# A change to a kernel

A Trainium2 kernel in raw Bass. Each change is traced through the code before it is run; then its result is given, and at the end why.

## The inputs

From the reference program:

~~~python
kernel_name = 'mk_pixart_seq_d4_seqx_r8_9d4382'
~~~

The reference program's inputs, by name, type and shape:

~~~text
x: float32 [16, 56, 128]
cond_1024: float32 [16, 128]
ctx_1024: float32 [16, 1500, 128]
L0_xcond_ln_gamma: float32 [128]
L0_xcond_ln_beta: float32 [128]
L0_xcond_Wq: float32 [128, 128]
L0_xcond_Wk: float32 [128, 128]
L0_xcond_Wv: float32 [128, 128]
L0_xcond_router_W: float32 [384, 3]
L0_xcond_router_b: float32 [3]
L0_xcond_e_w1: float32 [3, 384, 256]
L0_xcond_e_b1: float32 [3, 256]
L0_xcond_e_w2: float32 [3, 256, 128]
L0_xcond_e_b2: float32 [3, 128]
L0_xcond_gate_w1: float32 [384, 128]
L0_xcond_gate_b1: float32 [128]
L0_xcond_gate_w2: float32 [128, 128]
L0_xcond_gate_b2: float32 [128]
L0_xcond_out_w: float32 [128, 128]
L0_xcond_out_b: float32 [128]
L1_xcond_Wq: float32 [128, 128]
L1_xcond_bq: float32 [128]
L1_xcond_Wkv: float32 [128, 256]
L1_xcond_bkv: float32 [256]
L1_xcond_Wp: float32 [128, 128]
L1_xcond_bp: float32 [128]
L1_xcond_Wss_q: float32 [128, 256]
L1_xcond_bss_q: float32 [256]
L1_xcond_Wss_kv: float32 [128, 256]
L1_xcond_bss_kv: float32 [256]
L2_xcond_W_mod: float32 [128, 768]
L2_xcond_b_mod: float32 [768]
L2_xcond_W_qkv: float32 [128, 384]
L2_xcond_b_qkv: float32 [384]
L2_xcond_W_proj: float32 [128, 128]
L2_xcond_b_proj: float32 [128]
L2_xcond_W_qc: float32 [128, 128]
L2_xcond_b_qc: float32 [128]
L2_xcond_W_kvc: float32 [128, 256]
L2_xcond_b_kvc: float32 [256]
L2_xcond_W_cproj: float32 [128, 128]
L2_xcond_b_cproj: float32 [128]
L2_xcond_W_mlp1: float32 [128, 512]
L2_xcond_b_mlp1: float32 [512]
L2_xcond_W_mlp2: float32 [512, 128]
L2_xcond_b_mlp2: float32 [128]
L3_xcond_ln1_g: float32 [128]
L3_xcond_ln1_b: float32 [128]
L3_xcond_aff1_w: float32 [128, 256]
L3_xcond_aff1_b: float32 [256]
L3_xcond_ln2_g: float32 [128]
L3_xcond_ln2_b: float32 [128]
L3_xcond_aff2_w: float32 [128, 256]
L3_xcond_aff2_b: float32 [256]
L3_xcond_sa_qw: float32 [128, 128]
L3_xcond_sa_qb: float32 [128]
L3_xcond_sa_kw: float32 [128, 128]
L3_xcond_sa_kb: float32 [128]
L3_xcond_sa_vw: float32 [128, 128]
L3_xcond_sa_vb: float32 [128]
L3_xcond_sa_ow: float32 [128, 128]
L3_xcond_sa_ob: float32 [128]
L3_xcond_ca_qw: float32 [128, 128]
L3_xcond_ca_qb: float32 [128]
L3_xcond_ca_kw: float32 [128, 128]
L3_xcond_ca_kb: float32 [128]
L3_xcond_ca_vw: float32 [128, 128]
L3_xcond_ca_vb: float32 [128]
L3_xcond_ca_ow: float32 [128, 128]
L3_xcond_ca_ob: float32 [128]
L3_xcond_ffn_w1: float32 [128, 512]
L3_xcond_ffn_b1: float32 [512]
L3_xcond_ffn_w2: float32 [512, 128]
L3_xcond_ffn_b2: float32 [128]
~~~

## The kernel

This version passes the check below. Parts that the changes do not touch are left out, as marked.

~~~python
from collections import namedtuple
from contextlib import ExitStack
import concourse.bass as bass
from concourse import mybir
F32 = mybir.dt.float32
F16 = mybir.dt.float16
ALU = mybir.AluOpType
ACT = mybir.ActivationFunctionType
AX = mybir.AxisListType
B, T, D = 16, 56, 128
S = 1500
C = 12
KC = S // C
NT = 3
TC = C // NT
TK = S // NT
# ... lines 17 to 39 left out
CTX_BANK, MOD_BANK = 6, 5
CHAIN_BANK, SV_BANK, SELF_PV = 7, 6, D
CX_ROWS = ((0, 112), (112, KC))
LOADED = 16 * len(CX_ROWS)
HB = B // 2
# ... lines 45 to 80 left out
NM = 14
NORM = [("mean",), ("var",), ("spread",)]
def norm(k):
    return [(kind[0], k) for kind in NORM]
HIDDEN = [("hid", j) for j in range(DFF // D)]
QK = [("q", 0), ("k", 0)]
CHAINS = {
    ("entry", 1): norm(1) + [("cq", 0)],
    ("cross", 1): [("out", 0)] + norm(2) + QK,
    ("self", 2): [("out", 0)] + norm(3) + [("cq", 0)],
    ("cross", 2): [("out", 0)] + norm(4) + HIDDEN + [("ffn", 0)] + norm(5) + QK,
    ("self", 3): [("out", 0), ("cq", 0)],
    ("cross", 3): [("out", 0)] + norm(6) + HIDDEN + [("ffn", 0), ("rows", 0)],
# ... lines 94 to 99 left out
def chain_steps():
    steps, count = {}, dict(step_ready=0, step_done=0, step_done_act=0, step_fed=0, step_fed_act=0, step_root=0)
# ... lines 102 to 104 left out
    for stage, layer, u in CHAIN_ORDER:
        chain, was = [], None
        for kind, arg in CHAINS[stage, layer]:
# ... lines 108 to 110 left out
            elif kind in ("spread", "q") or kind == "out" or (kind, arg) == ("hid", 0) or (kind, layer) == ("cq", 1):
                fed = counted("step_fed")
            elif kind == "mean" and ((was == "out" and stage == "self") or (was == "ffn" and layer == 2)):
# ... lines 114 to 144 left out
def build(nc, x, cond, ctx, w, out, layers=4):
    with ExitStack() as stack:
        sems = {}
        def sem(name):
            if name not in sems:
                sems[name] = stack.enter_context(nc.semaphore(name))
            return sems[name]
        def sb(name, shape, dt=F32):
            return stack.enter_context(nc.sbuf_tensor(name, shape, dt))
        PS = stack.enter_context(nc.psum_tensor("PS", [128, 8, 512], F32))
        W = {}
# ... lines 156 to 158 left out
        for name in FIRST_WEIGHTS:
            W[name] = first_w[:, at:at + w[name].shape[1]].unsqueeze(1)
            at += w[name].shape[1]
        for name in WEIGHTS:
            if name not in FIRST_WEIGHTS:
                rows, cols = w[name].shape
                W[name] = sb(name, [128, rows // 128, cols])
        w1 = sb("w1", [128, E, 3, 2 * D])
        w2 = sb("w2", [128, E, 2, D])
# ... lines 168 to 190 left out
        to_dims = sb("to_dims", [128, 2, D])
        to_sums = sb("to_sums", [128, 2, D])
        parity = sb("parity", [PW, 2])
        pair_mask = sb("pair_mask", [PW, 2, D])
        eps = sb("eps", [128, 2])
        wkT = sb("wkT", [128, D])
        cond_sb = sb("cond_sb", [B, D])
        condT = sb("condT", [128, B])
        silu_t = sb("silu_t", [128, B])
        siluT = sb("siluT", [128, B])
        mod = sb("mod", [128, NM, B])
        X = sb("X", [128, R])
        A_first = sb("A_first", [128, 4, R])
# ... lines 204 to 210 stand in the diff
        cx0 += [v_sb[:, p, :, :, :].rearrange("p c r w -> p (c r w)")[:, 0:C * D].rearrange("p (c d) -> p c d", c=C)
                for p in range(2)]
        xrows = cxT[0:PW, 0:RT * D].rearrange("p (k d) -> p k d", k=RT)
        mean_all = sb("mean_all", [KC, B, C])
        var_all = sb("var_all", [KC, B, C])
        std_all = sb("std_all", [KC, B, C])
        rstd_all = sb("rstd_all", [KC, 2, B, C])
        stats = sb("stats", [KC, C, 6])
        aggr = sb("aggr", [KC, C, 2])
        norm_b = sb("norm_b", [KC, 2, 2, C])
        mod_b = sb("mod_b", [128, 2, 2])
        k_full = sb("k_full", [128, 2, S])
        k_hi = sb("k_hi", [128, S], F16)
        k_lo = sb("k_lo", [128, S], F16)
        k_st = sb("k_st", [128, 2, QUAD, S], F16)
# ... lines 226 to 229 left out
        k_dram = nc.dram_tensor("k_dram", [2 * QUAD, 2 * DH, len(PARTS), S], F16).ap()
        q_dram = nc.dram_tensor("q_dram", [2 * QUAD, 2 * DH, len(PARTS), B, PW], F16).ap()
# ... lines 232 to 237 left out
        probs = q_parts[0:KC, 0:RING * R].rearrange("p (n r) -> p n r", n=RING)
        q_split = sb("q_split", [128, 2, HB * PW], F16)
        qh, ql = [q_split[:, k, :].rearrange("p (b h t) -> p b h t", b=HB, h=2) for k in range(2)]
        qk_b = sb("qk_b", [128, 2, T])
        p0 = A_first[0:T, :, :].rearrange("p k r -> p (k r)")[:, 0:2 * S].rearrange("p (a s) -> p a s", a=2)
        pT0 = probs[0:KC, 0, 0:C * T]
# ... lines 244 to 251 left out
        v2_b = A[0][0:PW, 0:4 * D].rearrange("p (a s d) -> p a s d", a=2, s=2)
# ... lines 253 to 257 left out
        out_rows = [t[0:PW, 0:RT // 2 * D].rearrange("p (k d) -> p k d", d=D) for t in A[7:9]]
        s_mx = sb("s_mx", [T, NH])
        def ge(eng, name, value=1):
            if not (isinstance(value, int) and value <= 0):
                eng.wait_ge(sem(name), value)
# ... lines 263 to 267 left out
        def ahead(misc, steps, bank):
            for b, k in steps:
                misc((b, 0, b), k, bank)
# ... lines 271 to 299 left out
        def hspread(k, u):
            return mod[:, k, HB * u:HB * u + HB].unsqueeze(2).to_broadcast([128, HB, T])
        def by_batch(t):
            return t[:, :].rearrange("p (b t) -> p b t", b=B)
        def spread(k):
            return mod[:, k, :].unsqueeze(2).to_broadcast([128, B, T])
# ... lines 306 to 320 stand in the diff
            1: (W["L1_xcond_Wq"][:, 0, :], col("L1_xcond_bq")),
            2: (W["L2_xcond_W_qc"][:, 0, :], col("L2_xcond_b_qc")),
            3: (W["L3_xcond_ca_qw"][:, 0, :], col("L3_xcond_ca_qb")),
        }
        def cq_input(layer, u):
            return {1: hcols(A[4], u), 2: xh_h, 3: hcols(X, u)}[layer]
        SELF = {
            2: (0, [W["L2_xcond_W_qkv"][:, 0, k * D:(k + 1) * D] for k in range(3)],
                [col("L2_xcond_b_qkv", k) for k in range(3)],
                W["L2_xcond_W_proj"][:, 0, :], col("L2_xcond_b_proj")),
            3: (1, [W[f"L3_xcond_sa_{k}w"][:, 0, :] for k in "qkv"],
                [col(f"L3_xcond_sa_{k}b") for k in "qkv"],
                W["L3_xcond_sa_ow"][:, 0, :], col("L3_xcond_sa_ob")),
# ... lines 334 to 348 left out
        def _(sp):
            sp.dma_start(xrows[:, :, :], x.rearrange("b t d -> (b t) d").rearrange("(k p) d -> p k d", p=PW))\
              .then_inc(sem("x_loaded"), 16)
            sp.dma_start(cond_sb[:, :], cond).then_inc(sem("cond_loaded"), 16)
            vector_loads(sp, VECTORS[0::2], "vec_loaded")
            sp.dma_start(router_b[:, :], w["L0_xcond_router_b"].rearrange("(o e) -> o e", o=1).to_broadcast([128, E]))\
              .then_inc(sem("vec_loaded"), 16)
            def store_rows(u):
                ge(sp, *STEPS["cross", 3, u][-1].done)
                sp.dma_start(out.rearrange("b t d -> (b t) d")[u * HR:(u + 1) * HR].rearrange("(k p) d -> p k d", p=PW),
                             out_rows[u]).then_inc(sem("stored"), 16)
            for layer in range(layers):
                n0 = B * (layer - 1)
                def fetch(dst, b, signal):
                    rows = ctx[bass.ds(b, 1)].rearrange("o (p c) d -> (o p) c d", p=KC)
                    for lo, hi in CX_ROWS:
# ... lines 365 to 370 stand in the diff
                    else:
                        ge(sp, "cxT_ready", NT * (n0 + b - 1))
                    fetch(cx[:, p, :, :], b, f"cx_loaded{p}")
                def load0(b, r):
                    ge(sp, "ev_ready", b - 3)
                    ge(sp, "bn_done", b - 3)
                    fetch(cx0[r], b, f"cx0_loaded{r}")
                if layer == 0:
                    for b in range(4):
                        load0(b, b)
                    for name in WEIGHTS:
                        if name not in FIRST_WEIGHTS:
                            sp.dma_start(W[name][:, :, :], w[name].rearrange("(k p) n -> p k n", p=128))\
                              .then_inc(sem("w_loaded"), 16)
                    for e in range(E):
                        sp.dma_start(w1[:, e, :, :], w["L0_xcond_e_w1"][e].rearrange("(k p) n -> p k n", p=128))\
                          .then_inc(sem("w_loaded"), 16)
                        sp.dma_start(w2[:, e, :, :], w["L0_xcond_e_w2"][e].rearrange("(k p) n -> p k n", p=128))\
                          .then_inc(sem("w_loaded"), 16)
                    sp.wait_ge(sem("consts"), 7)
                    for a in range(2):
# ... lines 392 to 399 stand in the diff
                    n = n0 + b
                    ge_known(sp, (f"k_stacked{t}", STACKED * n), ("k_lo_done", NT * n + t + 1))
                    for j, part in enumerate(PARTS):
                        src = (k_hi, k_lo)[part]
                        sp.dma_start(k_dram[:, :, j, TK * t:TK * t + TK], src[:, TK * t:TK * t + TK])\
                          .then_inc(sem(f"k_out{t}"), 16)
                def k_in(batch, t):
                    b, i, p = batch
                    n = n0 + b
                    free = 0 if isinstance(b, int) and b < 2 else 2 * C * (n - 2) + 2 * TC * (t + 1)
                    ge_known(sp, ("scores_ready", free), (f"k_out{t}", WRITTEN * (n + 1)))
                    for a in range(2):
                        sp.dma_start(k_st[64 * a + 2:64 * a + ROWS, p, :, TK * t:TK * t + TK],
                                     k_dram[QUAD * a:QUAD * a + QUAD, :, :, TK * t:TK * t + TK]
                                     .rearrange("k d j s -> (d j) k s")).then_inc(sem(f"k_stacked{t}"), 16)
                def q_out(u):
                    ge(sp, "q_split", 2 * (layer - 1) + u + 1)
                    for j, part in enumerate(Q_PART_OF):
                        src = (qh, ql)[part]
                        sp.dma_start(q_dram[:, :, j, HB * u:HB * u + HB, :], src.rearrange("p b h t -> p b (h t)"))\
                          .then_inc(sem("q_out"), 16)
                def q_stack(u, rows=(0, 1)):
                    lo, hi = HB * u, HB * u + HB
                    sp.wait_ge(sem("q_out"), WRITTEN * (2 * (layer - 1) + u + 1))
                    for a in rows:
                        sp.dma_start(q_all[64 * a + 2:64 * a + ROWS, :, lo:hi, :].rearrange("p k b n -> p k (b n)"),
                                     q_dram[QUAD * a:QUAD * a + QUAD, :, :, lo:hi, :]
                                     .rearrange("k d j b n -> (d j) k (b n)")).then_inc(sem("q_stacked"), 16)
                def q_ready(u):
                    sp.wait_ge(sem("q_stacked"), STACKED * (2 * (layer - 1) + u + 1))
                def q_for(batch, dst, name):
                    b, i, p = batch
                    sp.dma_start(dst[0:64 + ROWS, p, :, :], q_all[0:64 + ROWS, :, bass.ds(b, 1), :].rearrange("p k o n -> p k (o n)"))\
                      .then_inc(sem(f"{name}{p}"), 16)
                def q_scores(batch):
                    ge(sp, "scores_ready", 2 * C * (n0 + batch[0] - 1))
                    q_for(batch, q_st, "q_loaded")
                def q_max(batch):
                    ge(sp, "max_ready", UNITS * (n0 + batch[0] - 1))
                    q_for(batch, q_mx, "q_mx_loaded")
# ... lines 440 to 446 stand in the diff
                    load((0, 0, 0))
                    load((1, 0, 1))
                    keys_first(0)
                    if layer == 1:
                        keys_first(1)
                    for p in range(2):
                        ge(sp, f"q_loaded{p}", 16 * HB * (layer - 1))
                        ge(sp, f"q_mx_loaded{p}", 16 * (HB - 1 + p) * (layer - 1))
# ... lines 455 to 461 left out
                def attend(batch, following, behind, third):
                    b, i, p = batch
                    if following:
                        if b:
                            k_in(following, 2)
                        q_scores(following)
                    if b == SPLIT_BATCH + 2:
# ... lines 469 to 476 stand in the diff
                        k_in(behind, 1)
                        k_out(behind, 2)
                    if b == SPLIT_BATCH:
                        q_out(1)
                    if b == SPLIT_BATCH + 1:
# ... lines 482 to 486 left out
            sp.wait_ge(sem("stored"), 32)
        @block.gpsimd
        def _(pool):
            pool.memset(ident[:, :], 0.0).then_inc(sem("ident_zero"), 1)
            pool.memset(mean_w[:, :], 1.0 / D).then_inc(sem("consts"), 1)
# ... lines 492 to 505 left out
            def qk_copy(b):
                if b > 1:
                    pool.wait_ge(sem("s0_ready"), NT * (b - 1))
                pool.tensor_copy(qk_b[:, b % 2, :], rows_of(A[5], b)).then_inc(sem("qk_copied"), 1)
# ... lines 510 to 531 left out
            def split_keys(layer, batch, t):
                b, i, p = batch
                n = B * (layer - 1) + b
                cols = slice(TK * t, TK * t + TK)
                ge_known(pool, ("k_full_done", NT * n + t + 1), (f"k_out{t}", WRITTEN * n))
                pool.tensor_copy(k_hi[:, cols], k_full[:, p, cols]).then_inc(sem("k_hi_done"), 1)
                ge_known(pool, ("k_hi_done", NT * n + t + 1))
                pool.tensor_tensor(k_lo[:, cols], k_full[:, p, cols], k_hi[:, cols], ALU.subtract)\
# ... lines 540 to 544 left out
            def cross_copies(layer, rest):
                cr = cross_of(layer)
                n0 = B * cr["n"]
                def copies(batch):
                    b, i, p = batch
                    if cr["norm"] is not None:
                        ge(pool, "cx_normed", n0 + b - 1)
                        pool.tensor_copy(norm_b[:, p, 0, :], mean_all[:, bass.ds(b, 1), :].rearrange("p o c -> p (o c)"))\
                            .then_inc(sem("norm_copied"), 1)
                        pool.tensor_copy(norm_b[:, p, 1, :],
                                         rstd_all[:, cr["norm"], bass.ds(b, 1), :].rearrange("p o c -> p (o c)"))\
                            .then_inc(sem("norm_copied"), 1)
                    if cr["mod"]:
                        ge(pool, "cxT_done", NT * (b - 1))
                        pool.tensor_copy(mod_b[:, p, :], mod[:, KV_SCALE:KV_SHIFT + 1, bass.ds(b, 1)]
                                         .rearrange("p k o -> p (k o)")).then_inc(sem("mod_copied"), 1)
                def normalise(batch):
                    b, i, p = batch
                    ge_known(pool, (f"cx_loaded{p}", LOADED * (B // 2 * (layer - 1) + i + 1)),
                             ("norm_copied", 2 * (n0 + b + 1)))
                    for c in range(C):
                        last = pool.tensor_scalar(cx[:, p, c, :], cx[:, p, c, :], norm_b[:, p, 0, c:c + 1],
                                                  norm_b[:, p, 1, c:c + 1], ALU.subtract, ALU.mult)
                    last.then_inc(sem("cx_normed"), 1)
                if not rest:
                    if layer == 1:
                        pool.wait_ge(sem("rstd_done"), 2)
                    if cr["norm"] is not None:
# ... lines 573 to 577 left out
                def attend(batch, following, behind, third):
                    if third and cr["norm"] is not None:
# ... lines 580 to 584 left out
                def first():
                    if cr["norm"] is not None:
# ... lines 587 to 606 left out
        def _(act):
            for name in FIRST_WEIGHTS:
                act.dma_start(W[name][:, :, :], w[name].rearrange("(k p) n -> p k n", p=128))\
# ... lines 610 to 619 left out
            act.wait_ge(sem("turned"), 1)
            for u in range(2):
                act.wait_ge(sem("ln_done"), u + 1)
                act.activation(halves(A[4])[:, u, :], halves(XH)[:, u, :], ACT.Identity, scale=col("L0_xcond_ln_gamma"),
                               bias=col("L0_xcond_ln_beta")).then_inc(sem("nx_done"), 1)
            act.wait_ge(sem("turned"), 2)
            act.activation(silu_t[:, :], condT[:, :], ACT.Tanh, scale=0.5).then_inc(sem("cond_tanh"), 1)
            def copy_ctx(b):
# ... lines 628 to 635 stand in the diff
                    act.wait_ge(sem("p0T_ready"), 2 * b + u + 1)
                    if u == 0:
                        ge(act, "ev_ready", b)
                    act.activation(pT0[:, u * 6 * T:(u + 1) * 6 * T], PS[0:KC, NT * (b % 2) + 1 + u, 0:6 * T], ACT.Copy)\
                       .then_inc(sem("p0T_done"), 1)
            def l0_exp(b):
                p = b % 2
                act.wait_ge(sem("neg0_done"), b + 1)
                act.activation(p0[:, p, :].rearrange("q (t k) -> q t k", t=NT), PS[0:T, 3 * p:3 * p + 3, 0:TK], ACT.Exp,
                               bias=neg0[:, p:p + 1], accum_out=sum0[:, p:p + 1]).then_inc(sem("p0_done"), 1)
            def copy_evidence(b):
                act.wait_ge(sem("ev_ready"), b + 1)
                act.activation(rows_of(A[6], b), PS[:, NT * (b % 2), 0:T], ACT.Copy).then_inc(sem("evT_done"), 1)
# ... lines 649 to 656 left out
            copy_evidence(B - 1)
            def preparation(layer):
                cr = cross_of(layer)
                n0 = B * cr["n"]
                def misc(batch, k, bank=MISC_BANK):
# ... lines 662 to 667 stand in the diff
                        if cr["mod"]:
                            if t == 0:
                                act.wait_ge(sem("mod_copied"), b + 1)
                            act.activation(dst, PS[:, bank, 0:TK], ACT.Identity, scale=mod_b[:, p, 0:1],
                                           bias=mod_b[:, p, 1:2]).then_inc(sem("cxT_done"), 1)
                        else:
                            act.activation(dst, PS[:, bank, 0:TK], ACT.Copy).then_inc(sem("cxT_done"), 1)
                    elif kind == "K":
                        act.wait_ge(sem("k_ready"), NT * n + t + 1)
                        ge(act, "k_lo_done", NT * (n - 2) + t + 1)
                        act.activation(k_full[:, p, TK * t:TK * t + TK], PS[:, bank, 0:TK], ACT.Identity, bias=cr["kb"])\
                           .then_inc(sem("k_full_done"), 1)
                    else:
                        act.wait_ge(sem("v_ready"), NT * n + t + 1)
                        act.activation(v_sb[:, p, TC * t:TC * t + TC, :, 0:2 * DH],
                                       PS[0:KC, bank, :].rearrange("p (c r d) -> p c r d", c=TC, r=NP), ACT.Copy)\
                           .then_inc(sem("v_done"), 1)
                return misc
            act.wait_ge(sem("stats_done"), B)
            for k in range(2):
                if k == 1:
                    act.wait_ge(sem("rstd_done"), 1)
                act.activation(std_all[:, :, :], var_all[:, :, :], ACT.Sqrt, bias=eps[0:KC, k:k + 1])\
                   .then_inc(sem("std_done"), 1)
            for e in range(E):
# ... lines 693 to 698 stand in the diff
                    ahead(misc1, AHEAD[3 * k:3 * k + 1], DENSE_BANK)
                act.wait_ge(sem("hid_ready"), k + 1)
                if k:
                    ge(act, "hid_done", k)
                act.activation(halves(A[7]), pair(1 + k % 2), ACT.Identity, bias=bias).then_inc(sem("hid_z"), 1)
# ... lines 704 to 709 left out
            def evacuate(step, bank):
                if step.kind == "var":
                    act.wait_ge(sem(step.ready[0]), step.ready[1])
                    act.activation(std8[:, 0, :], PS[0:PW, bank, 0:RT // 2], ACT.Ln,
# ... lines 714 to 716 left out
                elif step.kind == "hid":
                    act.wait_ge(sem(step.ready[0]), step.ready[1])
                    act.activation(hid_h[step.arg], PS[:, bank, 0:HR], ACT.Identity, bias=col(FFN[step.layer][1], step.arg))\
                       .then_inc(sem("step_done_act"), 1)
            def work_on(step):
# ... lines 722 to 724 left out
                elif (step.kind, step.arg) == HIDDEN[-1]:
# ... lines 726 to 728 left out
            def q_high(layer, u, h):
# ... lines 730 to 733 left out
                act.activation(qh[:, :, h, :], hbatch(cq_h), ACT.Copy, scale=mask[:, h:h + 1]).then_inc(sem("q_high"), 1)
            def cross(layer):
                cr = cross_of(layer)
                n0 = B * cr["n"]
                misc = preparation(layer)
                plan = CROSS_PLAN[layer]
                def shift_rows(batch):
                    b, i, p = batch
                    act.wait_ge(sem(f"q_loaded{p}"), 16 * (B // 2 * cr["n"] + i + 1))
                    act.wait_ge(sem("shift_ready"), n0 + b + 1)
                    act.activation(q_st[64:66, p, :, :], PS[64:66, MX_BANK, 0:QUAD * PW].rearrange("p (k n) -> p k n", k=QUAD),
                                   ACT.Copy).then_inc(sem("shift_done1"), 1)
                def attend(batch, following, behind, _):
                    b, i, p = batch
                    for c in range(C):
                        n = C * (n0 + b) + c
                        of_next, k = SLOT_MISC.get(c - 1, (False, None))
                        if k is not None and (following if of_next else behind):
# ... lines 752 to 755 left out
                        for u in range(2):
                            act.wait_ge(sem("scores_ready"), 2 * n + u + 1)
                            act.activation(probs[:, c % RING, u * HR:(u + 1) * HR],
                                           PS[0:KC, (2 * c + u) % SC_RING, 0:HR], ACT.Exp).then_inc(sem("exp_done"), 1)
# ... lines 760 to 763 left out
                    if C - 1 in SLOT_MISC and behind:
                        misc(behind, SLOT_MISC[C - 1][1])
# ... lines 766 to 768 left out
            def self_attention(layer):
# ... lines 770 to 776 left out
                def back(batch):
# ... lines 778 to 781 left out
                    act.activation(pT_b, PS[0:PW, 4, 0:NP * T], ACT.Copy).then_inc(sem("spT_done"), 1)
# ... lines 783 to 818 left out
        def _(pe):
            mm = pe.matmul
            def linear(dst, weights, rows, signal):
                for u in range(2):
                    for k, (wt, r) in enumerate(zip(weights, rows)):
                        last = mm(dst[:, u, :], wt, r(u), start=(k == 0), stop=(k == len(rows) - 1))
# ... lines 825 to 832 left out
            def norm_steps(k):
# ... lines 834 to 836 left out
                for u in range(2):
                    mm(pair(0)[:, u, :], mean_w[:, :], halves(X)[:, u, :], start=True, stop=True).then_inc(sem("ln_mean"), 1)
                for u in range(2):
                    pe.wait_ge(sem("ln_squared"), 2 * k + u + 1)
                    for j in range(RT // 2):
                        r = (RT // 2 * u + j) * PW
                        last = mm(PS[0:PW, 4 + u, j:j + 1], SQ[:, r:r + PW], mean_w[:, 0:1], start=True, stop=True)
                    last.then_inc(sem("ln_var"), 1)
                for u in range(2):
                    pe.wait_ge(sem("ln_rstd"), 2 * k + u + 1)
                    for j in range(RT // 2):
                        last = mm(PS[:, 2 + u, j * PW:(j + 1) * PW], rstd8[:, u, j:j + 1].to_broadcast([PW, 128]),
# ... lines 849 to 857 left out
            pe.transpose(PS[:, 7, 0:D], W["L0_xcond_Wk"][:, 0, :], ident[:, :]).then_inc(sem("wkT_ready"), 1)
            for u in range(2):
                pe.wait_ge(sem("nx_done"), u + 1)
                mm(pair(2)[:, u, :], W["L0_xcond_Wq"][:, 0, :], half_of(A[4])(u), start=True, stop=True)\
                    .then_inc(sem("q0_ready"), 1)
            pe.wait_ge(sem("turned"), 3)
            for u in range(2):
                pe.wait_ge(sem("q0_done"), u + 1)
                mm(pair(1)[:, u, :], wkT[:, :], half_of(A[5])(u), start=True, stop=True)\
                    .then_inc(sem("qk_ready"), 1)
            def modulations():
                pe.wait_ge(sem("silu_done"), 1)
                pe.wait_ge(sem("turned"), 2)
                pe.wait_ge(sem("turned"), 3)
                k = 0
                for name, m in MODS:
                    for j in range(m):
                        rhs = condT if name.startswith("L3") else siluT
                        last = mm(PS[:, MOD_BANK, k * B:(k + 1) * B], W[name][:, 0, j * D:(j + 1) * D], rhs[:, :],
# ... lines 877 to 879 left out
            def turn_ctx(b):
                r = b % 4
                pe.wait_ge(sem(f"cx0_loaded{r}"), LOADED * (b // 4 + 1))
                for t in range(NT):
                    n = NT * b + t
                    ge(pe, "cxT0_done", n - 1)
                    for c in range(TC):
                        last = pe.transpose(PS[:, CTX_BANK + n % 2, c * KC:(c + 1) * KC], cx0[r][:, TC * t + c, :],
                                            ident[0:KC, 0:KC])
                    last.then_inc(sem("cxT0_ready"), 1)
            def l0_scores(b):
                p = b % 2
                pe.wait_ge(sem("qk_copied"), b + 1)
                ge(pe, "evT_done", b - 1)
                if b == 1:
# ... lines 895 to 901 stand in the diff
                pe.wait_ge(sem("p0_done"), b + 1)
                pe.wait_ge(sem("diag0_done"), b + 1)
                for u in range(2):
                    for c in range(6):
                        k = 6 * u + c
                        last = mm(PS[0:KC, 3 * p + 1 + u, c * T:(c + 1) * T], p0[:, p, k * KC:(k + 1) * KC], diag0[:, p, :],
                                  start=True, stop=True)
                    last.then_inc(sem("p0T_ready"), 1)
            def l0_evidence(b):
                pe.wait_ge(sem("p0T_done"), 2 * (b + 1))
                for c in range(C):
                    last = mm(PS[:, NT * (b % 2), 0:T], cx0[b % 4][:, c, :], pT0[:, c * T:(c + 1) * T],
                              start=(c == 0), stop=(c == C - 1))
                last.then_inc(sem("ev_ready"), 1)
            def preparation(layer):
                cr = cross_of(layer)
                n0 = B * cr["n"]
                def misc(batch, k, bank=MISC_BANK, behind_step=None):
# ... lines 920 to 929 stand in the diff
                            pe.wait_ge(sem("k_full_done"), NT * n + wt + 1)
                        else:
# ... lines 932 to 954 stand in the diff
            turn_ctx(0)
            l0_scores(0)
            modulations()
            for b in range(B):
                if b:
# ... lines 960 to 968 left out
            linear(pair(0), [W["L0_xcond_Wv"][:, 0, :]], [half_of(A[6])], "evid_ready")
# ... lines 970 to 972 left out
            for e in range(E):
                rw = W["L0_xcond_router_W"]
                linear(pair(1 + e), [rw[:, k, e:e + 1].to_broadcast([128, 128]) for k in range(3)], comb, "router_ready")
            misc1 = preparation(1)
            for k in range(2 * E + 1):
                if k == 0:
                    pe.wait_ge(sem("router_logits"), 1)
                elif k == 1:
# ... lines 981 to 984 left out
                if k < 2 * E:
                    wts = [w1[:, k // 2, j, (k % 2) * D:(k % 2 + 1) * D] for j in range(3)]
                else:
                    wts = [W["L0_xcond_gate_w1"][:, j, :] for j in range(3)]
# ... lines 989 to 1001 left out
            if layers > 1:
                ge(pe, "v_done", 2 * NT - 1)
            linear(pair(0), [W["L0_xcond_gate_w2"][:, 0, :]], [half_of(OALL)], "gate_ready")
            pe.wait_ge(sem("expert_done"), E)
            linear(pair(3), [W["L0_xcond_out_w"][:, 0, :]], [half_of(A[6])], "delta_ready")
            def evacuated(layer, batch, k):
                kind, t = MISC[k]
                return {"T": "cxT_done", "K": "k_full_done", "V": "v_done"}[kind], NT * (B * (layer - 1) + batch[0]) + t + 1
            def multiply(step, bank):
                kind, layer, u = step.kind, step.layer, step.u
                f = FFN.get(layer)
                dst = PS[:, bank, 0:HR]
# ... lines 1014 to 1021 left out
                if kind == "out":
                    wt = cross_of(layer)["ow"] if step.stage == "cross" else SELF[layer][3]
                    last = mm(dst, wt, hcols(A[5], u), start=True, stop=True)
                elif kind == "mean":
                    last = mm(dst, mean_w[:, :], hcols(X, u), start=True, stop=True)
                elif kind == "var":
                    for j in range(RT // 2):
                        last = mm(PS[0:PW, bank, j:j + 1], sq_h[:, j * PW:(j + 1) * PW], mean_w[:, 0:1], start=True, stop=True)
                elif kind == "spread":
                    for j in range(RT // 2):
                        last = mm(PS[:, bank, j * PW:(j + 1) * PW], rstd8[:, u, j:j + 1].to_broadcast([PW, 128]),
                                  ident[0:PW, 0:PW], start=True, stop=True)
                elif kind == "hid":
                    last = mm(dst, W[f[0]][:, 0, step.arg * D:(step.arg + 1) * D], hcols(A[4], u), start=True, stop=True)
                elif kind == "ffn":
                    for j in range(4):
                        last = mm(dst, W[f[2]][:, j, :], hid_h[j], start=(j == 0), stop=(j == 3))
                elif kind == "q":
                    last = mm(dst, SELF[layer + 1][1][0], hcols(A[4], u), start=True, stop=True)
                elif kind == "k":
                    last = mm(dst, SELF[layer + 1][1][1], hcols(A[4], u), start=True, stop=True)
                elif kind == "cq":
                    last = mm(dst, CROSS_Q[layer][0], cq_input(layer, u), start=True, stop=True)
                else:
                    for j in range(RT // 2):
                        last = pe.transpose(PS[0:PW, bank, j * D:(j + 1) * D],
                                            X[:, u * HR + j * PW:u * HR + (j + 1) * PW], ident[:, :])
                last.then_inc(sem("step_ready"), 1)
            def cross(layer):
                cr = cross_of(layer)
                n0 = B * cr["n"]
# ... lines 1053 to 1055 left out
                pe.wait_ge(sem("v_done"), NT * (n0 + 2) - 1)
# ... lines 1057 to 1061 left out
                def unit(batch, u, joined=None):
                    b, i, p = batch
                    n = n0 + b
                    if joined is not None and u == 1:
                        pe.wait_ge(sem("attn_out"), PAIRS * cr["n"] + joined)
# ... lines 1067 to 1078 left out
                    mm(PS[0:PW, MX_BANK + u % MX_RING, 0:TK], q_mx[rows, p, k, :] if b else q_all[rows, k, 0, :],
                       k_st[64 * a:64 * a + ROWS, p, k, TK * t:TK * t + TK], start=True, stop=True)\
                        .then_inc(sem("max_ready"), 1)
                def shift(batch):
                    b, i, p = batch
                    pe.wait_ge(sem("split_done"), n0 + b + 1)
                    pe.wait_ge(sem("max_done"), UNITS * (n0 + b + 1))
                    for r in range(NP):
                        a, k = r // QUAD, r % QUAD
                        last = mm(PS[64 * a:64 * a + 2, MX_BANK, k * PW:k * PW + PW], msplit[:, r, :],
                                  ident16[0:PW, 0:PW], start=True, stop=True, skip_group_check=True)
                    last.then_inc(sem("shift_ready"), 1)
                def values(batch, c):
# ... lines 1092 to 1094 left out
                    if c % TC == 0:
                        pe.wait_ge(sem("v_done"), NT * (n0 + b) + c // TC + 1)
# ... lines 1097 to 1104 left out
                def join_pair(i, following):
                    pe.wait_ge(sem("attn_read"), n0 + 2 * i + 2)
                    if following:
                        pe.wait_ge(sem("max_done"), UNITS * (n0 + following[0] + 1) - 1)
# ... lines 1109 to 1113 left out
                def scores(batch, c):
                    b, i, p = batch
                    n = C * (n0 + b) + c
                    if c == 0:
                        pe.wait_ge(sem(f"q_loaded{p}"), 16 * (B // 2 * cr["n"] + i + 1))
                        pe.wait_ge(sem("shift_done"), n0 + b + 1)
                        pe.wait_ge(sem("shift_done1"), n0 + b + 1)
# ... lines 1121 to 1238 left out
        def _(dve):
# ... lines 1240 to 1260 left out
            dve.tensor_copy(vec[:, :], PS[:, 5, 0:nv]).then_inc(sem("turned"), 1)
            dve.wait_ge(sem("condT_ready"), 1)
            dve.tensor_copy(condT[:, :], PS[:, 6, 0:B]).then_inc(sem("turned"), 1)
            dve.wait_ge(sem("wkT_ready"), 1)
            dve.tensor_copy(wkT[:, :], PS[:, 7, 0:D]).then_inc(sem("turned"), 1)
# ... lines 1266 to 1270 left out
            dve.wait_ge(sem("turned"), 2)
# ... lines 1272 to 1306 left out
            dve.wait_ge(sem("turned"), 1)
# ... lines 1308 to 1313 left out
            def read_modulations():
# ... lines 1315 to 1318 left out
                for ga, be, ln in ((GAMMA_1, BETA_1, "L3_xcond_ln1"), (GAMMA_2, BETA_2, "L3_xcond_ln2")):
                    then(dve.scalar_tensor_tensor(out=mod[:, be, :], in0=mod[:, ga, :], scalar=col(ln + "_b"),
                                                  in1=mod[:, be, :], op0=ALU.mult, op1=ALU.add))
                    dve.tensor_scalar(mod[:, ga, :], mod[:, ga, :], col(ln + "_g"), None, ALU.mult).then_inc(sem("mod_done"), 1)
            def row_stats(b, chunks):
                r = b % 4
                dve.wait_ge(sem(f"cx0_loaded{r}"), LOADED * (b // 4 + 1))
# ... lines 1326 to 1329 left out
            def l0_max(b):
                p = b % 2
                for t in range(NT):
                    dve.wait_ge(sem("s0_ready"), NT * b + t + 1)
                    dve.tensor_reduce(max3[:, p, t:t + 1], PS[0:T, 3 * p + t, 0:TK], AX.X, ALU.max).then_inc(sem("max0"), 1)
# ... lines 1335 to 1483 left out
            def cross(layer):
                cr = cross_of(layer)
                n0 = B * cr["n"]
                plan = CROSS_PLAN[layer]
                def unit(batch, u):
                    b, i, p = batch
                    t, r = u // NP, QUAD * (u % 2) + u % NP // 2
                    dve.wait_ge(sem("max_ready"), UNITS * (n0 + b) + u + 1)
# ... lines 1492 to 1503 left out
                def shift_rows(batch):
                    b, i, p = batch
                    dve.wait_ge(sem(f"q_loaded{p}"), 16 * (B // 2 * cr["n"] + i + 1))
                    dve.wait_ge(sem("shift_ready"), n0 + b + 1)
                    dve.tensor_copy(q_st[0:2, p, :, :].rearrange("p k n -> p (k n)"), PS[0:2, MX_BANK, 0:QUAD * PW])\
                       .then_inc(sem("shift_done"), 1)
                def finish(batch):
                    b, i, p = batch
                    n = n0 + b
                    dve.wait_ge(sem("pv_done"), C * (n + 1))
# ... lines 1514 to 1633 left out
~~~

## The check

Each version is built for the chip and then run in the instruction-level simulator with its race detector on. The run must end, and the outputs must be finite and agree with the reference within bounds. A version can fail by a data race, a semaphore race, a deadlock, NaN or inf, wrong values, a read of memory that it has not written, or a refusal by the build. The simulator fills memory that was never written with NaN and refuses most reads of bytes that still belong to an earlier tile.

## Change 1, to the kernel above

~~~diff
--- before.py
+++ after.py
@@ -204,7 +204,11 @@
         A = [A_first[:, k, :] for k in range(4)] + [sb(f"A{i}", [128, R]) for i in range(4, 10)]
         CEN, SQ, XH = A[0], A[1], A[3]
         OALL = sb("OALL", [128, R])
-        cx = sb("cx", [KC, 2, C, D])
+        cx_rows = sb("cx", [128, 2, C, D])
+        cx = cx_rows[0:KC, :, :, :]
+        xT_dram = nc.dram_tensor("xT_dram", [B, 128, S], F32).ap()
+        def turned_ctx(p):
+            return cx_rows[:, p, :, :].rearrange("p c d -> p (c d)")[:, 0:S]
         cxT = sb("cxT", [128, S])
         v_sb = sb("v_sb", [KC, 2, C, NP, VW])
         cx0 = [cx[:, 0, :, :], cx[:, 1, :, :]]
@@ -306,15 +310,15 @@
         block = stack.enter_context(nc.Block())
         def cross_of(layer):
             if layer == 1:
-                return dict(n=0, norm=0, mod=True, kw=W["L1_xcond_Wkv"][:, 0, 0:D], vw=W["L1_xcond_Wkv"][:, 0, D:2 * D],
+                return dict(n=0, norm=0, mod=True, turned=False, kw=W["L1_xcond_Wkv"][:, 0, 0:D], vw=W["L1_xcond_Wkv"][:, 0, D:2 * D],
                             kb=col("L1_xcond_bkv", 0), vb=col("L1_xcond_bkv", 1),
                             ow=W["L1_xcond_Wp"][:, 0, :], ob=col("L1_xcond_bp"))
             if layer == 2:
-                return dict(n=1, norm=1, mod=False, kw=W["L2_xcond_W_kvc"][:, 0, 0:D],
+                return dict(n=1, norm=1, mod=False, turned=False, kw=W["L2_xcond_W_kvc"][:, 0, 0:D],
                             vw=W["L2_xcond_W_kvc"][:, 0, D:2 * D],
                             kb=col("L2_xcond_b_kvc", 0), vb=col("L2_xcond_b_kvc", 1),
                             ow=W["L2_xcond_W_cproj"][:, 0, :], ob=col("L2_xcond_b_cproj"))
-            return dict(n=2, norm=None, mod=False, kw=W["L3_xcond_ca_kw"][:, 0, :], vw=W["L3_xcond_ca_vw"][:, 0, :],
+            return dict(n=2, norm=None, mod=False, turned=True, kw=W["L3_xcond_ca_kw"][:, 0, :], vw=W["L3_xcond_ca_vw"][:, 0, :],
                         kb=col("L3_xcond_ca_kb"), vb=col("L3_xcond_ca_vb"),
                         ow=W["L3_xcond_ca_ow"][:, 0, :], ob=col("L3_xcond_ca_ob"))
         CROSS_Q = {
@@ -365,6 +369,14 @@
                         sp.dma_start(dst[lo:hi], rows[lo:hi]).then_inc(sem(signal), 16)
                 def load(batch):
                     b, i, p = batch
+                    if layer == 3:
+                        ge(sp, "cxT_ready", NT * min(n0, n0 + b - 1))
+                        ge(sp, "v_ready", NT * (n0 + b - 1))
+                        for k in range(2):
+                            sp.wait_ge(sem(f"xT_kept{k}"), 8 * B)
+                        for lo in (0, 64):
+                            sp.dma_start(turned_ctx(p)[lo:lo + 64], xT_dram[b, lo:lo + 64]).then_inc(sem(f"cx_loaded{p}"), 16)
+                        return
                     if layer == 1 and isinstance(b, int) and b < 2:
                         ge(sp, "ev_ready", B - 3 + b)
                         ge(sp, "bn_done", B - 3 + b)
@@ -392,8 +404,13 @@
                         for r in range(64 * a, 64 * a + 2):
                             sp.dma_start(k_st[r:r + 1, :, :, :].rearrange("o p k s -> o (p k) s"),
                                          ones_row.unsqueeze(1).to_broadcast([1, 2 * QUAD, S])).then_inc(sem("k_ones"), 16)
-                    for b in range(4, B):
-                        load0(b, b % 4)
+                    def keep(b):
+                        sp.wait_ge(sem("cxT0_done"), NT * (b + 1))
+                        sp.dma_start(xT_dram[b], k_full[:, b % 2, :]).then_inc(sem(f"xT_kept{b % 2}"), 16)
+                    for b in range(B):
+                        keep(b)
+                        if b and b + 3 < B:
+                            load0(b + 3, (b + 3) % 4)
                     continue
                 def k_out(batch, t):
                     b, i, p = batch
@@ -440,7 +457,8 @@
                 def keys_first(b):
                     for t in range(NT):
                         k_out((b, 0, b), t)
-                    load((b + 2, 1, b))
+                    if layer < 3 or b == 0:
+                        load((b + 2, 1, b))
                     for t in range(NT):
                         k_in((b, 0, b), t)
                 def first():
@@ -469,8 +487,10 @@
                         q_ready(1)
                     if behind:
                         q_max(behind)
-                        if b + 4 < B:
+                        if layer < 3 and b + 4 < B:
                             load((b + 4, i + 2, p))
+                        if layer == 3 and b + 3 < B:
+                            load((b + 3, (b + 3) // 2, 1 - p))
                         k_out(behind, 0)
                         k_in(behind, 0)
                         k_out(behind, 1)
@@ -628,8 +648,10 @@
                 for t in range(NT):
                     n = NT * b + t
                     act.wait_ge(sem("cxT0_ready"), n + 1)
-                    ge(act, "s0_ready", n - NT + 1)
-                    act.activation(cxT[:, TK * t:TK * t + TK], PS[:, CTX_BANK + n % 2, 0:TK], ACT.Copy)\
+                    ge(act, "s0_ready", n - 2 * NT + 1)
+                    if b > 1:
+                        ge(act, f"xT_kept{b % 2}", 16 * (b // 2))
+                    act.activation(k_full[:, b % 2, TK * t:TK * t + TK], PS[:, CTX_BANK + n % 2, 0:TK], ACT.Copy)\
                        .then_inc(sem("cxT0_done"), 1)
             def copy_probs(b):
                 for u in range(2):
@@ -662,6 +684,8 @@
                     b, i, p = batch
                     n = n0 + b
                     kind, t = MISC[k]
+                    if kind == "T" and cr["turned"]:
+                        return
                     if kind == "T":
                         act.wait_ge(sem("cxT_ready"), NT * n + t + 1)
                         dst = cxT[:, TK * t:TK * t + TK]
@@ -693,6 +717,8 @@
                 act.wait_ge(sem("router_shifted"), e + 1)
                 act.activation(A[e][:, :], A[e][:, :], ACT.Exp).then_inc(sem("router_exp"), 1)
             misc1 = preparation(1)
+            for k in range(2):
+                act.wait_ge(sem(f"xT_kept{k}"), 8 * B)
             for k in range(2 * E + 1):
                 bias = col("L0_xcond_e_b1", k) if k < 2 * E else col("L0_xcond_gate_b1")
                 if layers > 1:
@@ -895,7 +921,7 @@
                     pe.wait_ge(sem("mod_done"), 1)
                 for t in range(NT):
                     pe.wait_ge(sem("cxT0_done"), NT * b + t + 1)
-                    mm(PS[0:T, 3 * p + t, 0:TK], qk_b[:, p, :], cxT[:, TK * t:TK * t + TK], start=True, stop=True)\
+                    mm(PS[0:T, 3 * p + t, 0:TK], qk_b[:, p, :], k_full[:, p, TK * t:TK * t + TK], start=True, stop=True)\
                         .then_inc(sem("s0_ready"), 1)
             def turn_probs(b):
                 p = b % 2
@@ -920,10 +946,16 @@
                     b, i, p = batch
                     n = n0 + b
                     kind, t = MISC[k]
+                    if kind == "T" and cr["turned"]:
+                        return
+                    source = turned_ctx(p) if cr["turned"] else cxT
                     if behind_step:
                         pe.wait_ge(sem(behind_step.done[0]), behind_step.done[1])
                     if k == 0:
                         ge(pe, "v_done", NT * n)
+                    elif cr["turned"] and k == NT:
+                        ge(pe, "v_done", NT * n)
+                        pe.wait_ge(sem(f"cx_loaded{p}"), LOADED * (B // 2 * cr["n"] + i + 1))
                     else:
                         was, wt = MISC[k - 1]
                         if was == "K":
@@ -932,23 +964,22 @@
                             ge(pe, {"T": "cxT_done", "V": "v_done"}[was], NT * n + wt + 1)
                     if kind == "T":
                         if t == 0:
-                            if cr["norm"] is None:
-                                pe.wait_ge(sem(f"cx_loaded{p}"), LOADED * (B // 2 * cr["n"] + i + 1))
-                            else:
-                                pe.wait_ge(sem("cx_normed"), n + 1)
+                            pe.wait_ge(sem("cx_normed"), n + 1)
                         for c in range(TC):
                             last = pe.transpose(PS[:, bank, c * KC:(c + 1) * KC], cx[:, p, TC * t + c, :],
                                                 ident[0:KC, 0:KC])
                         last.then_inc(sem("cxT_ready"), 1)
                     elif kind == "K":
-                        pe.wait_ge(sem("cxT_done"), NT * n + t + 1)
-                        mm(PS[:, bank, 0:TK], cr["kw"], cxT[:, TK * t:TK * t + TK], start=True, stop=True)\
+                        if not cr["turned"]:
+                            pe.wait_ge(sem("cxT_done"), NT * n + t + 1)
+                        mm(PS[:, bank, 0:TK], cr["kw"], source[:, TK * t:TK * t + TK], start=True, stop=True)\
                             .then_inc(sem("k_ready"), 1)
                     else:
-                        pe.wait_ge(sem("cxT_done"), NT * n + t + 1)
+                        if not cr["turned"]:
+                            pe.wait_ge(sem("cxT_done"), NT * n + t + 1)
                         for c in range(TC):
                             k0 = (TC * t + c) * KC
-                            last = mm(PS[0:KC, bank, c * D:(c + 1) * D], cxT[:, k0:k0 + KC], cr["vw"],
+                            last = mm(PS[0:KC, bank, c * D:(c + 1) * D], source[:, k0:k0 + KC], cr["vw"],
                                       start=True, stop=True)
                         last.then_inc(sem("v_ready"), 1)
                 return misc
~~~

### Trace

1. Hunks in order.
 - Allocation: `cx` becomes `cx_rows[0:KC]` of a 128-partition buffer; DRAM `xT_dram` [16,128,1500] and the view `turned_ctx(p)` are new.
 - `cross_of`: a `turned` flag, true only for n=2 (layer 3).
 - SP `load`: a layer 3 branch with waits on `cxT_ready`, `v_ready`, `xT_kept0/1`, then two DMAs on `cx_loaded{p}`.
 - SP layer 0: `keep(b)` stores `k_full[:, b%2]` to `xT_dram[b]`; `load0` is interleaved with it.
 - SP `keys_first` and `attend`: in layer 3 the loads move (b+3 instead of b+4, slot 1-p).
 - ACT `copy_ctx`: destination `k_full` instead of `cxT`, with changed waits.
 - ACT `misc`: T skipped when turned. ACT before the expert loop: waits on `xT_kept{k}` at 8*B.
 - PE `l0_scores`: reads `k_full`. PE `misc`: T skipped, K and V read `source`, a new branch at `k == NT`.

2. Shapes and space. KC=125, C=12, D=128, TK=500, TC=4. `cx` already reserved 2*12*128*4 = 12288 bytes on every partition, since a smaller partition count still reserves all 128; SBUF does not grow. `turned_ctx` flattens 1536 elements and takes 1500, within the row. `cx` used through an AP slice keeps its indices. Closed.

3. Column order. The layer 0 transpose puts chunk c of third t at `c*KC` in the bank, and ACT copies it to `TK*t`, so `k_full` column (TC*t+c)*125+k holds row k*12+c. In `misc` K reads `TK*t` and V reads `k0=(TC*t+c)*KC`, the same layout as `cxT`. Values agree, apart from no normalisation, and layer 3 has `norm=None`. Closed.

4. Layer 0 double buffer. Is slot b%2 free when ACT writes it? The earlier reader is batch b-2, third t, whose `s0_ready` count is 3(b-2)+t+1 = n-6+1, exactly the wait. The store is covered by `ge(act, f"xT_kept{b % 2}", 16 * (b // 2))`: b=2 waits kept0>=16 (keep 0), b=3 kept1>=16, b=15 kept1>=112 (keeps 1..13, seven stores). `keep(b)` waits `cxT0_done` 3(b+1), so its source is complete. keep(2) cannot be issued until copy 2 ended, which had waited for keep(0); one store per semaphore is in flight, so no two DMAs can fill one count. No race here.

5. PE scores. `l0_scores` waits `cxT0_done` NT*b+t+1 and reads slot p=b%2. PSUM banks are unchanged: copies read banks 6 and 7, and `turn_ctx` still waits `cxT0_done` n-1. The loosened `s0_ready` guards only the SBUF destination, which now has two slots.

6. Does the SP order in layer 0 block? The order is keep(0), keep(1), load0(4), keep(2), load0(5), ..., keep(12), load0(15), keep(13..15). keep(b) needs the transposes of b, loaded by load0(b), issued after keep(b-3). load0(b+1) after keep(b-2) waits `ev_ready` b-2, evidence of batch b-3. ACT's copy of b needs keep(b-2), issued before that load0. Every dependence points to an earlier batch. The exact PE and ACT loop bodies are left out, but a lookahead of one or two batches fits.

7. `k_full` entering layer 1. ACT's first K write in `misc1` waits `k_ready`, which PE raises after its layer 0 score matmuls (MATMULs complete in program order, as the Trainium skill's TensorE page says). The store reads are covered by the added `xT_kept{k}` waits at 128 = 16*8, with eight batches per parity. They sit before the loop that calls `ahead(misc1, ...)`. Closed.

8. `cxT` no longer written in layer 0. It aliases `xrows`. The first write is now in layer 1's T, after `cxT_ready` from PE, behind PE's reads of `xrows` in program order. The reader of the old layer 0 contents, `l0_scores`, was moved too. Closed.

9. Layer 3 loads, n0=32. b=0: `cxT_ready` 3*31=93 and `v_ready` 93; slot 0 was last transposed by layer 2's batch 14, index 30, covered. b=1: 96, covering index 31. b=2: min caps `cxT_ready` at 96, which layer 2 reaches, and `v_ready` 99 means batch 0's last V matmul is done. b=15: `v_ready` 3*46=138 covers batch 13, index 45, the prior user of slot 1. Without the cap this wait would never be met; with it the count agrees.

10. Are the DRAM reads ordered? Each load waits both `xT_kept{k}` at 128, all stores landed. The two DMAs raise `cx_loaded{p}` by 32 = LOADED, so PE's `LOADED * (8*2 + i + 1)` stays exact. The next load of a slot follows `v_ready` of a batch that waited for the previous one. No count mixing.

11. Does each batch load once? load 0 and load 1 in `first`, load 2 in `keys_first(0)`, the second `keys_first` skips, then attend(0) loads 3 in slot 1, attend(1) loads 4 in slot 0, and attend(12) loads 15 in slot 1. All 16 are covered; parity 1-p matches b+3.

12. Can load(b+3) in attend(b) block SP? It waits V third 2 of batch b+1, and SP's `k_out(behind,0)` sits behind it. PE's entry wait `v_done` NT*(n0+2)-1 shows that before cross starts only the last V third of batch 1 may be outstanding, so attend(b) has V(b+1,2) left and then prepares b+2. That V precedes the K of b+2 in the `misc` order, so it does not need `k_out(b+2)`. load(2) waits batch 0's V, prepared before cross. No cycle in the printed waits.

13. PE `misc` when turned. The `k == NT` branch supposes that MISC[3] is the first K, with T at 0..2; the constant is left out. It replaces the `cxT_done` wait with `v_done` NT*n for the bank and the `cx_loaded` wait for data. Later K and V follow on the same engine. ACT skips the same T, so `k_ready`, `k_full_done`, `v_ready` and `v_done` keep their counts.

14. Remaining waits on the now frozen `cxT_done`. Total after layer 2 is 96. Pool's wait is under `cr["mod"]`, layer 1 only. `evacuated(layer, batch, k)` still maps T to `cxT_done` with 3*(32+b)+t+1 >= 97 for layer 3, which could never be met, and a skipped T also skips its `behind_step` wait. Whether any call passes a T of layer 3 is in omitted lines. It stays open, and is the one route to a hang.

15. Weighing. The printed accesses are ordered: the riskiest new one, ACT rewriting `k_full` under a store, closes at `ge(act, f"xT_kept{b % 2}", 16 * (b // 2))`; the reload of `cx_rows` closes at `ge(sp, "v_ready", NT * (n0 + b - 1))`. The only residual risk is a hang through `evacuated` on a skipped T. The forecast is a pass, with deadlock as the main alternative.

Verdict before the run: it passes the check (chance of passing: 66 in 100).

### Result

The version passed the check. It also gave the right result on a Trainium2 chip.

## Why change 1 passed

A near version failed with a semaphore race:

~~~text
SemaphoreRace: Activation (I-4073) waits for semaphore $111 xT_kept >= 16, which can be met by SP (I-118) (incremented it to 16) and also by SP (I-120) (incremented it to 32): on hardware the wait may pass after either.
~~~

From that version to this one:

~~~diff
--- before.py
+++ after.py
@@ -373,5 +373,6 @@
                         ge(sp, "cxT_ready", NT * min(n0, n0 + b - 1))
                         ge(sp, "v_ready", NT * (n0 + b - 1))
-                        sp.wait_ge(sem("xT_kept"), 16 * B)
+                        for k in range(2):
+                            sp.wait_ge(sem(f"xT_kept{k}"), 8 * B)
                         for lo in (0, 64):
                             sp.dma_start(turned_ctx(p)[lo:lo + 64], xT_dram[b, lo:lo + 64]).then_inc(sem(f"cx_loaded{p}"), 16)
@@ -406,5 +407,5 @@
                     def keep(b):
                         sp.wait_ge(sem("cxT0_done"), NT * (b + 1))
-                        sp.dma_start(xT_dram[b], k_full[:, b % 2, :]).then_inc(sem("xT_kept"), 16)
+                        sp.dma_start(xT_dram[b], k_full[:, b % 2, :]).then_inc(sem(f"xT_kept{b % 2}"), 16)
                     for b in range(B):
                         keep(b)
@@ -650,5 +651,5 @@
                     ge(act, "s0_ready", n - 2 * NT + 1)
                     if b > 1:
-                        ge(act, "xT_kept", 16 * (b - 1))
+                        ge(act, f"xT_kept{b % 2}", 16 * (b // 2))
                     act.activation(k_full[:, b % 2, TK * t:TK * t + TK], PS[:, CTX_BANK + n % 2, 0:TK], ACT.Copy)\
                        .then_inc(sem("cxT0_done"), 1)
@@ -717,5 +718,6 @@
                 act.activation(A[e][:, :], A[e][:, :], ACT.Exp).then_inc(sem("router_exp"), 1)
             misc1 = preparation(1)
-            act.wait_ge(sem("xT_kept"), 16 * B)
+            for k in range(2):
+                act.wait_ge(sem(f"xT_kept{k}"), 8 * B)
             for k in range(2 * E + 1):
                 bias = col("L0_xcond_e_b1", k) if k < 2 * E else col("L0_xcond_gate_b1")
~~~

The weakest place is ACT rewriting a `k_full` slot that a `keep` store may still be reading. `ge(act, f"xT_kept{b % 2}", 16 * (b // 2))` protects it. For b=2 it asks `xT_kept0` for 16, which only `keep(0)` can supply: `keep(2)` waits for `cxT0_done` 9, and batch 2's copies come after ACT's wait. Each parity semaphore therefore has one store in flight. At b=15 the wait is 112, the seven stores of the odd batches 1 to 13.

The near version put every store on one `xT_kept` and waited for `16 * (b - 1)`. At b=2 that is 16, the value in the message. `keep(1)` needs only `cxT0_done` 6, so it can be in flight with `keep(0)`. The message names two SP increments, I-118 to 16 and I-120 to 32; they are likely `keep(0)` and `keep(1)`.

The deciding rule is in the message and in the Trainium skill's DMA page: with two DMAs in flight on one semaphore, partial completions of the later can fill the count of the earlier. ACT could then overwrite slot 0 during its store. The near version on a chip: not run.

Reuse of `cx_rows` in layer 3 rests on `ge(sp, "v_ready", NT * (n0 + b - 1))`: at b=15 it asks for 138, which covers batch 13, the slot's last user.

The trace in hindsight. The forecast was right. Step 4 decided it: it derived "one store per semaphore is in flight" from `keep(2)` depending on batch 2's copies, the exact property the near version lacked. Step 3 has one slip: with `c` the chunk within third `t`, column `(TC*t+c)*125+k` holds row `k*12+TC*t+c`, not `k*12+c`; its conclusion that the layout equals that of `cxT` stands. Step 6 leaned on left-out PE and ACT loop bodies, step 8 on left-out reads of `xrows`, step 12 on the left-out `SLOT_MISC` schedule, and step 13 on `MISC` holding T at 0 to 2. Step 14's doubt is settled for the simulator and for the chip run: the count of 97 or more, against a total of 96, is never waited for in a way that hangs.

To carry over. When a change adds DMA stores from a two-slot buffer, check whether the store for the other slot can be in flight together with the store that one slot's reuse waits for; if so, give each slot its own semaphore and confirm that the next store on it cannot be issued before that wait is met or before the stores that the wait counts have completed.
